# Attention-conv kernel: early Exp on ScalarE, a shorter start for each image's first block, and output normalisation redistributed over ScalarE, VectorE and GpSimd

A Trainium2 kernel in raw Bass, reviewed for correctness before it was run.

## The reference

~~~python
import numpy as np
import jax
import jax.numpy as jnp
def _softmax(x, axis=-1):
    return jax.nn.softmax(x, axis=axis)
def _gelu(x):
    return jax.nn.gelu(x, approximate=True)
def _silu(x):
    return jax.nn.silu(x)
def _sigmoid(x):
    return jax.nn.sigmoid(x)
def _layernorm(x, axis=-1, eps=1e-5):
    m = jnp.mean(x, axis=axis, keepdims=True)
    v = jnp.var(x, axis=axis, keepdims=True)
    return (x - m) / jnp.sqrt(v + eps)
def _scatter_add(tgt, idx, src, axis=0):
    return tgt.at[idx].add(src)
def _segment_sum(src, seg, n):
    return jax.ops.segment_sum(src, seg, n)
kernel_name = 'mk_conv_seq_d1_conv_nchw256_136b67'
def setup_inputs(seed: int = 0):
    np.random.seed(seed)
    _w = jnp.asarray
    def _rec_inputs():
        import jax
        import jax.numpy as jnp
        _gk = jax.random.key(seed)
        x = -0.0002928 + 1 * jax.random.normal(jax.random.fold_in(_gk, 1), (4, 256, 64, 64), jnp.float32)
        return x
    x = _rec_inputs()
    def _L0_conv_setup():
        import jax, jax.numpy as jnp
        import numpy as np
        B, C, H, W = (4, 256, 64, 64)
        CK = C // 8
        key = jax.random.key(seed)
        ks = jax.random.split(key, 9)
        s = 0.02
        return {'x': jax.random.normal(ks[0], (B, C, H, W), dtype=jnp.float32), 'Wq': jax.random.normal(ks[1], (CK, C), dtype=jnp.float32) * s, 'bq': jnp.zeros((CK,), dtype=jnp.float32), 'Wk': jax.random.normal(ks[2], (CK, C), dtype=jnp.float32) * s, 'bk': jnp.zeros((CK,), dtype=jnp.float32), 'Wv': jax.random.normal(ks[3], (C, C), dtype=jnp.float32) * s, 'bv': jnp.zeros((C,), dtype=jnp.float32), 'gamma': jnp.asarray(0.01, dtype=jnp.float32), 'Wf': jax.random.normal(ks[4], (C, 2 * C), dtype=jnp.float32) * s, 'bf': jnp.zeros((C,), dtype=jnp.float32)}
    _L0_conv_all = _L0_conv_setup()
    _L0_conv_in = {k: v for k, v in _L0_conv_all.items() if k in ('Wq', 'bq', 'Wk', 'bk', 'Wv', 'bv', 'gamma', 'Wf', 'bf', )}
    del _L0_conv_all
    return {
        "x": x,
        "L0_conv_Wq": _L0_conv_in["Wq"],
        "L0_conv_bq": _L0_conv_in["bq"],
        "L0_conv_Wk": _L0_conv_in["Wk"],
        "L0_conv_bk": _L0_conv_in["bk"],
        "L0_conv_Wv": _L0_conv_in["Wv"],
        "L0_conv_bv": _L0_conv_in["bv"],
        "L0_conv_gamma": _L0_conv_in["gamma"],
        "L0_conv_Wf": _L0_conv_in["Wf"],
        "L0_conv_bf": _L0_conv_in["bf"],
    }
def reference(x, L0_conv_Wq, L0_conv_bq, L0_conv_Wk, L0_conv_bk, L0_conv_Wv, L0_conv_bv, L0_conv_gamma, L0_conv_Wf, L0_conv_bf):
    import jax
    import jax.numpy as jnp
    def _L0_conv_ref(x, Wq, bq, Wk, bk, Wv, bv, gamma, Wf, bf):
        import jax, jax.numpy as jnp
        import numpy as np
        B, C, H, W = (4, 256, 64, 64)
        CK = C // 8
        b, c, h, w = x.shape
        n = h * w
        xf = x.reshape(b, c, n)
        q = jnp.einsum('oc,bcn->bon', Wq, xf) + bq[None, :, None]
        k = jnp.einsum('oc,bcn->bon', Wk, xf) + bk[None, :, None]
        v = jnp.einsum('oc,bcn->bon', Wv, xf) + bv[None, :, None]
        d_k = q.shape[1]
        att = jnp.einsum('bdi,bdj->bij', q, k) / jnp.sqrt(jnp.asarray(d_k, x.dtype))
        att = jax.nn.softmax(att, axis=-1)
        out = jnp.einsum('bcj,bij->bci', v, att).reshape(b, c, h, w)
        out = gamma * out
        cat = jnp.concatenate([out, x], axis=1)
        fused = jnp.einsum('oc,bchw->bohw', Wf, cat) + bf[None, :, None, None]
        return fused
    def _gn(v, G=32, eps=1e-5):
        B_, C_, H_, W_ = v.shape
        g = v.reshape(B_, G, C_ // G, H_, W_)
        m = jnp.mean(g, axis=(2, 3, 4), keepdims=True)
        s = jnp.var(g, axis=(2, 3, 4), keepdims=True)
        return ((g - m) / jnp.sqrt(s + eps)).reshape(v.shape)
    def _ln_c(v, eps=1e-6):
        m = jnp.mean(v, axis=1, keepdims=True)
        s = jnp.var(v, axis=1, keepdims=True)
        return (v - m) / jnp.sqrt(s + eps)
    def _ln_t(v, eps=1e-5):
        m = jnp.mean(v, axis=-1, keepdims=True)
        s = jnp.var(v, axis=-1, keepdims=True)
        return (v - m) / jnp.sqrt(s + eps)
    def _to_tokens(v):
        B_, C_, H_, W_ = v.shape
        return v.reshape(B_, C_, H_ * W_).transpose(0, 2, 1)
    def _from_tokens(t, like):
        B_, C_, H_, W_ = like.shape
        return t.transpose(0, 2, 1).reshape(B_, C_, H_, W_)
    x = _L0_conv_ref(x, L0_conv_Wq, L0_conv_bq, L0_conv_Wk, L0_conv_bk, L0_conv_Wv, L0_conv_bv, L0_conv_gamma, L0_conv_Wf, L0_conv_bf)
    return x
_drawn_inputs = setup_inputs
def setup_inputs(seed=0):
    import zlib
    import numpy as np
    out = dict(_drawn_inputs(seed))
    spreads = {'L0_conv_bq': (0.0, 2.0),
     'L0_conv_bk': (0.0, 2.0),
     'L0_conv_bv': (0.0, 2.0),
     'L0_conv_bf': (0.0, 0.1)}
    factors = {'L0_conv_Wq': 25.934, 'L0_conv_Wk': 25.584, 'L0_conv_Wv': 25.517}
    for name, (base, spread) in spreads.items():
        noise = np.random.default_rng([zlib.crc32(name.encode()), seed]).standard_normal(out[name].shape)
        drawn = base * np.exp(spread * noise) if base else spread * noise
        out[name] = jnp.asarray(drawn.astype(out[name].dtype))
    for name, factor in factors.items():
        out[name] = (out[name] * factor).astype(out[name].dtype)
    return out
~~~

## The kernel before

This version passed the check below.

~~~python
import concourse.bass as bass
from concourse import mybir
from contextlib import ExitStack
F32 = mybir.dt.float32
F32R = mybir.dt.float32r
ALU = mybir.AluOpType
ACT = mybir.ActivationFunctionType
AX_X = mybir.AxisListType.X
P = 128
W = 512
def attention_conv(nc, x, wkqT, wv, wf1T, wf2T, vectors, out):
    IMAGES, C_IN, N = x.shape
    CK = wkqT.shape[1] // 2
    VECTORS = vectors.shape[1]
    KT = C_IN // P
    CHUNKS = N // W
    JT = N // P
    PAIRS = JT // 2
    QT = W // P
    JC = W // P
    MAXMM = QT * CHUNKS
    R3 = 3 * CK
    RM = R3 + 2
    SCALE = float(CK) ** -0.5
    LAST = CHUNKS - 1
    PB = 4
    FIN_SLOT = 11
    IP = 4
    assert C_IN == KT * P == 2 * P and R3 == 96 and CHUNKS == 8 and PAIRS == 16
    x_v = x.rearrange("b (k p) n -> b p k n", p=P)
    out_v = out.rearrange("b (k p) n -> b p k n", p=P)
    with ExitStack() as ctx:
        def sb(name, shape, dt):
            return ctx.enter_context(nc.sbuf_tensor(name, shape, dt))
        def sem(name):
            return ctx.enter_context(nc.semaphore(name))
        keys = sb("keys", [RM, N], F32R)
        queries = sb("queries", [RM, N], F32R)
        q_stat = sb("q_stat", [R3, W], F32R)
        val_hi = sb("val_hi", [P, JT, C_IN], F32R)
        val_lo = sb("val_lo", [P, JT, C_IN], F32R)
        conv = sb("conv", [P, KT, N], F32)
        xf = sb("xf", [P, 2, KT, W], F32)
        probs = sb("probs", [P, PB, 2, W], F32)
        hi = sb("hi", [P, 2, 2, W], F32R)
        lo = sb("lo", [P, 2, 2, W], F32R)
        acc = sb("acc", [P, 2, W], F32)
        acc_sum = sb("acc_sum", [P, W], F32)
        acc_hi = sb("acc_hi", [P, W], F32R)
        acc_lo = sb("acc_lo", [P, W], F32R)
        o_raw = sb("o_raw", [P, KT, W], F32)
        part_max = sb("part_max", [P, QT, CHUNKS], F32)
        cols = sb("cols", [P, QT, RM], F32R)
        inv_sum = sb("inv_sum", [P, W], F32)
        neg_max = sb("neg_max", [P, QT, 1], F32)
        wvf_hi = sb("wvf_hi", [P, KT, C_IN], F32R)
        wvf_lo = sb("wvf_lo", [P, KT, C_IN], F32R)
        wf2_hi = sb("wf2_hi", [P, KT, C_IN], F32R)
        wf2_lo = sb("wf2_lo", [P, KT, C_IN], F32R)
        wkq_hi = sb("wkq_hi", [P, KT, 4, CK], F32R)
        wkq_lo = sb("wkq_lo", [P, KT, 4, CK], F32R)
        kq = sb("kq", [P, W], F32R)
        place_k = sb("place_k", [P, R3], F32R)
        place_q = sb("place_q", [P, R3], F32R)
        ident = sb("ident", [P, P], F32R)
        ones = sb("ones", [P, P], F32R)
        vec = sb("vec", [P, VECTORS], F32)
        bv_c, bf_c, gam = vec[:, 0:KT], vec[:, KT:2 * KT], vec[:, 2 * KT:2 * KT + 1]
        bkq = vec[:, 2 * KT + 1:2 * KT + 2]
        bias = sb("bias", [P, KT], F32)
        raw = conv[:, 0, :]
        wv_raw = raw[:, 0:512].rearrange("p (k n) -> p k n", k=KT)
        wf1_raw = raw[:, 512:1024].rearrange("p (k n) -> p k n", k=KT)
        wf2_raw = raw[:, 1024:1536].rearrange("p (k n) -> p k n", k=KT)
        wkq_raw = raw[:, 1536:1536 + KT * 2 * CK].rearrange("p (k n) -> p k n", k=KT)
        id_raw = raw[:, 1792:1920]
        ps_s = ctx.enter_context(nc.psum_tensor("ps_s", [P, 4, W], F32))
        ps_m = ctx.enter_context(nc.psum_tensor("ps_m", [P, 2, W], F32))
        ps_o = ctx.enter_context(nc.psum_tensor("ps_o", [P, KT, W], F32))
        wkq_loaded, wvf_loaded, wf2_loaded = sem("wkq_loaded"), sem("wvf_loaded"), sem("wf2_loaded")
        vec_loaded = sem("vec_loaded")
        id_zeroed = sem("id_zeroed")
        id_made = sem("id_made")
        wkq_hi_done, wf2_hi_done = sem("wkq_hi_done"), sem("wf2_hi_done")
        wkq_split, wf2_split = sem("wkq_split"), sem("wf2_split")
        w_split = sem("w_split")
        wvf_ready = sem("wvf_ready")
        wvf_hi_done = sem("wvf_hi_done")
        consts_done = sem("consts_done")
        x_loaded = [sem(f"x_loaded{i}") for i in range(2)]
        x_hi_done = sem("x_hi_done")
        x_split = sem("x_split")
        kq_ready, kq_hi_done, kq_split = sem("kq_ready"), sem("kq_hi_done"), sem("kq_split")
        k_placed, q_placed, k_out, q_out = sem("k_placed"), sem("q_placed"), sem("k_out"), sem("q_out")
        conv_ready, conv_done = sem("conv_ready"), sem("conv_done")
        v_ready, v_hi_done, v_free = sem("v_ready"), sem("v_hi_done"), sem("v_free")
        q_stat_ready = sem("q_stat_ready")
        m_ready, m_free = sem("m_ready"), sem("m_free")
        neg_max_done, cols_hi_done, cols_ready = sem("neg_max_done"), sem("cols_hi_done"), sem("cols_ready")
        rows_ready, max_rows_copied = sem("rows_ready"), sem("max_rows_copied")
        s_ready, probs_done, exp_done = sem("s_ready"), sem("probs_done"), sem("exp_done")
        p_hi_done, p_lo_done, pv_done = sem("p_hi_done"), sem("p_lo_done"), sem("pv_done")
        acc_done, acc_folded = sem("acc_done"), sem("acc_folded")
        acc_hi_done, acc_lo_done = sem("acc_hi_done"), sem("acc_lo_done")
        sums0_ready = sem("sums0_ready")
        sums_ready, inv_done, last_sums_copied = sem("sums_ready"), sem("inv_done"), sem("last_sums_copied")
        o_copied0, o_copied1, o_raw_free = sem("o_copied0"), sem("o_copied1"), sem("o_raw_free")
        o_scaled, finished = sem("o_scaled"), sem("finished")
        stored = [sem(f"stored{i}") for i in range(CHUNKS)]
        def span(n):
            return bass.ds(n * W, W)
        def snap(eng, value):
            return value if isinstance(value, int) else eng.snap(value)
        def images(eng, project, attend, finish_last):
            def project_image(b, first):
                project(b, 0, 0, None if first else 0, False)
                project(b, 0, 1, None if first else 1, False)
                with eng.Fori(1, CHUNKS // 2 - 1) as c2:
                    project(b, c2, 0, None, False)
                    project(b, c2, 1, None, False)
                project(b, CHUNKS // 2 - 1, 0, None, False)
                project(b, CHUNKS // 2 - 1, 1, None, True)
            def attend_image(b, last_image):
                attend(b, 0, True, False, last_image)
                with eng.Fori(1, LAST) as n:
                    attend(b, n, False, False, last_image)
                attend(b, LAST, False, True, last_image)
            project_image(0, True)
            with eng.Fori(0, IMAGES - 1) as b:
                attend_image(b, False)
                project_image(b + 1, False)
            attend_image(IMAGES - 1, True)
            finish_last(IMAGES * CHUNKS)
        block = ctx.enter_context(nc.Block())
        @block.sync
        def _(sp):
            def load(b, c):
                sp.dma_start(xf[:, c % 2], x_v[bass.ds(b, 1), :, :, c * W:(c + 1) * W].rearrange(
                    "b p k n -> p (b k) n")).then_inc(x_loaded[c % 2], 16)
            def store(b, n):
                sp.wait_ge(finished, b * CHUNKS + (n + 2))
                sp.dma_start(out_v[bass.ds(b, 1), :, :, n * W:(n + 1) * W].rearrange("b p k n -> p (b k) n"),
                             conv[:, :, n * W:(n + 1) * W]).then_inc(stored[n], 16)
            for c in range(CHUNKS):
                if c >= 2:
                    sp.wait_ge(x_split, c - 1)
                load(0, c)
                if c == 0:
                    sp.dma_start(vec[:], vectors).then_inc(vec_loaded, 16)
            with sp.Fori(0, IMAGES - 1) as b:
                stores = {0: (0, 1), 2: range(2, LAST), LAST: (LAST,)}
                for c in range(CHUNKS):
                    for n in stores.get(c, ()):
                        store(b, n)
                    sp.wait_ge(x_split, b * CHUNKS + (CHUNKS + c - 1))
                    sp.wait_ge(stored[c], b * 16 + 16)
                    load(b + 1, c)
            for n in range(CHUNKS):
                store(IMAGES - 1, n)
            for n in range(CHUNKS):
                sp.wait_ge(stored[n], 16 * IMAGES)
        @block.tensor
        def _(pe):
            def fold_weights():
                pe.wait_ge(wvf_loaded, 32)
                pe.wait_ge(vec_loaded, 16)
                for ct in range(KT):
                    for k in range(KT):
                        nc.tensor.matmul(ps_o[:, ct, 0:C_IN], wv_raw[:, k, ct * P:(ct + 1) * P], wf1_raw[:, k, :],
                                         start=(k == 0), stop=(k == KT - 1))
                for ot in range(KT):
                    for k in range(KT):
                        last = nc.tensor.matmul(ps_m[:, ot, 0:1], wf1_raw[:, k, ot * P:(ot + 1) * P], bv_c[:, k:k + 1],
                                                start=(k == 0), stop=(k == KT - 1))
                last.then_inc(wvf_ready, 1)
            def product3(dst, a_hi, a_lo, b_hi, b_lo, halfway=None):
                terms = [(a, b, k) for k in range(KT) for a, b in ((a_hi, b_hi), (a_hi, b_lo), (a_lo, b_hi))]
                for i, (a, b, k) in enumerate(terms):
                    if i == len(terms) // 2 and halfway:
                        halfway()
                    last = nc.tensor.matmul(dst, a(k), b(k), start=(i == 0), stop=(i == len(terms) - 1))
                return last
            def max_scores(B, k):
                i, c = k % QT, k // QT
                pe.wait_ge(m_free, B * MAXMM + k + 1)
                nc.tensor.matmul(ps_m[:, k % 2], q_stat[:, i * P:(i + 1) * P], keys[0:R3, c * W:(c + 1) * W],
                                 start=True, stop=True).then_inc(m_ready, 1)
            def project(b, c2, p, finishing, last_chunk):
                c = c2 * 2 + p
                C = snap(pe, b * CHUNKS + c)
                xh = lambda k: hi[:, p, k, :]
                xl = lambda k: lo[:, p, k, :]
                def project_kq():
                    product3(ps_s[:, 0], lambda k: wkq_hi[:, k], lambda k: wkq_lo[:, k], xh, xl).then_inc(kq_ready, 1)
                def place_kq():
                    pe.wait_ge(kq_split, C + 1)
                    nc.tensor.matmul(ps_s[0:R3, 0], place_k[:], kq[:], start=True, stop=True).then_inc(k_placed, 1)
                    nc.tensor.matmul(ps_s[0:R3, 1], place_q[:], kq[:], start=True, stop=True).then_inc(q_placed, 1)
                def convolve(ot, halfway=None):
                    product3(ps_s[:, 2 + ot], lambda k: wf2_hi[:, k, ot * P:(ot + 1) * P],
                             lambda k: wf2_lo[:, k, ot * P:(ot + 1) * P], xh, xl, halfway).then_inc(conv_ready, 1)
                def project_values(j):
                    if j % 2 == 0:
                        pe.wait_ge(v_free, C * 2 + (j // 2 + 1))
                    last = product3(ps_o[:, j // 2, (j % 2) * C_IN:(j % 2 + 1) * C_IN],
                                    lambda k: hi[:, p, k, j * P:(j + 1) * P], lambda k: lo[:, p, k, j * P:(j + 1) * P],
                                    lambda k: wvf_hi[:, k], lambda k: wvf_lo[:, k])
                    if j % 2:
                        last.then_inc(v_ready, 1)
                def max_scores_0(j):
                    if j == 0:
                        pe.wait_ge(k_out, C + 1)
                        pe.wait_ge(q_stat_ready, b * (CHUNKS + 1) + 1)
                    pe.wait_ge(m_free, b * (CHUNKS * MAXMM) + (c * QT + (j + 1)))
                    nc.tensor.matmul(ps_m[:, j % 2], q_stat[:, j * P:(j + 1) * P], keys[0:R3, span(c)],
                                     start=True, stop=True).then_inc(m_ready, 1)
                pe.wait_ge(x_split, C + 1)
                if last_chunk:
                    project_kq()
                    convolve(0)
                    convolve(1, place_kq)
                    max_scores_0(0)
                    max_scores_0(1)
                    project_values(0)
                    max_scores_0(2)
                    max_scores_0(3)
                    project_values(1)
                    project_values(2)
                    turn_columns(b * CHUNKS)
                    project_values(3)
                    pe.wait_ge(q_out, C + 1)
                    pe.wait_ge(max_rows_copied, b * CHUNKS + 1)
                    scores(0, 0)
                    pe.wait_ge(conv_done, C * 2 + 2)
                    scores(0, 1)
                    return
                very_first = isinstance(C, int) and C == 0
                if very_first:
                    pe.wait_ge(wkq_split, 1)
                project_kq()
                if very_first:
                    fold_weights()
                    pe.wait_ge(wf2_split, 1)
                convolve(0)
                if finishing == 0:
                    sum_probs(b * CHUNKS)
                convolve(1, place_kq)
                if very_first:
                    pe.wait_ge(w_split, 1)
                if finishing == 0:
                    pe.wait_ge(o_copied0, b * CHUNKS)
                    pe.wait_ge(o_copied1, b * CHUNKS)
                for j in range(JC):
                    project_values(j)
                    if j == JC - 1:
                        pe.wait_ge(q_out, C + 1)
                        pe.wait_ge(conv_done, C * 2 + 2)
                    if j == 1 and finishing == 0:
                        pe.wait_ge(last_sums_copied, b)
                    max_scores_0(j)
            def turn_columns(B):
                pe.wait_ge(cols_ready, B + 1)
                for i in range(QT):
                    last = nc.tensor.matmul(ps_m[0:RM, 0, i * P:(i + 1) * P], cols[:, i, :], ident[:],
                                            start=True, stop=True)
                last.then_inc(rows_ready, 1)
            def sum_probs(B):
                pe.wait_ge(acc_lo_done, B)
                nc.tensor.matmul(ps_m[:, 1], ones[:], acc_hi[:], start=True, stop=False)
                nc.tensor.matmul(ps_m[:, 1], ones[:], acc_lo[:], start=False, stop=True).then_inc(sums_ready, 1)
            def scores(n, t):
                for h in range(2):
                    j = 2 * t + h
                    last = nc.tensor.matmul(ps_s[:, 2 * (t % 2) + h], keys[:, j * P:(j + 1) * P], queries[:, span(n)],
                                            start=True, stop=True)
                last.then_inc(s_ready, 1)
            def attend(b, n, first, last_block, last_image):
                B = snap(pe, b * CHUNKS + n)
                for t in range(PAIRS):
                    if not first and t == FIN_SLOT:
                        if not last_block:
                            pe.wait_ge(m_free, B * MAXMM + (2 * MAXMM + 2))
                        sum_probs(B)
                    if t == FIN_SLOT + 1 and not last_block:
                        turn_columns(B + 1)
                    if not first and t == FIN_SLOT + 4:
                        pe.wait_ge(inv_done, B * IP)
                    lead = {c: [(v, hi, h, c) for h in range(2) for v in (val_hi, val_lo)] for c in range(KT)}
                    trail = {c: [(val_hi, lo, h, c) for h in range(2)] for c in range(KT)}
                    if t < PAIRS - 1:
                        terms = lead[0] + lead[1] + trail[0] + trail[1]
                    else:
                        terms = lead[0] + trail[0] + lead[1] + trail[1]
                    after_lead = max(i for i, term in enumerate(terms) if term[1] is hi) + 1
                    if t == 0 and not last_block:
                        pe.wait_ge(q_stat_ready, b * (CHUNKS + 1) + (n + 2))
                        max_scores(B + 1, 0)
                        max_scores(B + 1, 1)
                    pe.wait_ge(p_hi_done, B * PAIRS + (t + 1))
                    if t == 0 and first:
                        pe.wait_ge(v_free, b * (2 * CHUNKS) + (2 * CHUNKS + 2))
                    elif t == 0:
                        pe.wait_ge(o_copied0, B)
                    for i, (v, p, h, c) in enumerate(terms):
                        if p is lo and terms[i - 1][1] is hi:
                            pe.wait_ge(p_lo_done, B * PAIRS + (t + 1))
                        if i == after_lead:
                            if t < PAIRS - 2:
                                scores(n, t + 2)
                            elif not last_block:
                                if t == PAIRS - 2:
                                    pe.wait_ge(max_rows_copied, B + 2)
                                scores(n + 1, t + 2 - PAIRS)
                        if t == 0 and i == len(lead[0]) and not first:
                            pe.wait_ge(o_copied1, B)
                        last = nc.tensor.matmul(ps_o[:, c], v[:, 2 * t + h, c * P:(c + 1) * P], p[:, t % 2, h, :],
                                                start=(t == 0 and i in (0, len(lead[0]))),
                                                stop=(t == PAIRS - 1 and i in (5, 11)))
                        if t == PAIRS - 1 and i == 5:
                            last.then_inc(sums0_ready, 1)
                        if i == len(terms) - 1:
                            last.then_inc(pv_done, 1)
                        k = 3 * t + i // 4
                        if not last_block and i % 4 == 1 and k < MAXMM and k > 1:
                            max_scores(B + 1, k)
            def finish_last(B):
                sum_probs(B)
            images(pe, project, attend, finish_last)
        @block.scalar
        def _(act):
            act.dma_start(wkq_raw, wkqT.rearrange("(k p) n -> p k n", p=P)).then_inc(wkq_loaded, 16)
            act.dma_start(wv_raw, wv.rearrange("(k p) n -> p k n", p=P)).then_inc(wvf_loaded, 16)
            act.dma_start(wf1_raw, wf1T.rearrange("(k p) n -> p k n", p=P)).then_inc(wvf_loaded, 16)
            act.dma_start(wf2_raw, wf2T.rearrange("(k p) n -> p k n", p=P)).then_inc(wf2_loaded, 16)
            act.wait_ge(wkq_loaded, 16)
            nc.scalar.activation(wkq_hi[:].rearrange("p k (r u) c -> p k r (u c)", r=2),
                                 wkq_raw.unsqueeze(2).broadcast_to((P, KT, 2, 2 * CK)), ACT.Copy).then_inc(wkq_hi_done, 1)
            def split_x(C, p, k, reused):
                act.wait_ge(x_loaded[p], k * 16)
                if reused:
                    act.wait_ge(v_ready, C * 2 - 2)
                nc.scalar.activation(hi[:, p], xf[:, p], ACT.Copy).then_inc(x_hi_done, 1)
            def project(b, c2, p, finishing, last_chunk):
                c = c2 * 2 + p
                C = snap(act, b * CHUNKS + c)
                if isinstance(C, int) and C == 0:
                    split_x(0, 0, 1, False)
                    act.wait_ge(wf2_loaded, 16)
                    nc.scalar.activation(wf2_hi[:], wf2_raw, ACT.Copy).then_inc(wf2_hi_done, 1)
                if finishing == 0:
                    split_acc(b * CHUNKS)
                act.wait_ge(kq_ready, C + 1)
                if isinstance(C, int) and C == 0:
                    act.wait_ge(vec_loaded, 16)
                nc.scalar.activation(kq[:], ps_s[:, 0], ACT.Identity, bias=bkq).then_inc(kq_hi_done, 1)
                if isinstance(C, int) and C == 0:
                    act.wait_ge(wvf_ready, 1)
                    nc.scalar.activation(wvf_hi[:], ps_o[:, :, 0:C_IN], ACT.Copy).then_inc(wvf_hi_done, 1)
                    act.wait_ge(w_split, 1)
                def keys_out():
                    act.wait_ge(k_placed, C + 1)
                    nc.scalar.activation(keys[0:R3, span(c)], ps_s[0:R3, 0], ACT.Copy).then_inc(k_out, 1)
                def conv_out(ot):
                    act.wait_ge(conv_ready, C * 2 + (ot + 1))
                    nc.scalar.activation(conv[:, ot, span(c)], ps_s[:, 2 + ot], ACT.Identity,
                                         bias=bias[:, ot:ot + 1]).then_inc(conv_done, 1)
                if finishing == 0:
                    act.wait_ge(sums_ready, b * CHUNKS)
                    nc.scalar.activation(inv_sum[:], ps_m[:, 1], ACT.Copy).then_inc(last_sums_copied, 1)
                if last_chunk:
                    conv_out(0)
                    keys_out()
                    conv_out(1)
                else:
                    if finishing == 0:
                        act.wait_ge(pv_done, b * (CHUNKS * PAIRS))
                    split_x(C + 1, 1 - p, b * (CHUNKS // 2) + (c2 + p) + 1, not (isinstance(c, int) and c == 0))
                    conv_out(0)
                    keys_out()
                    conv_out(1)
                for h in range(2):
                    act.wait_ge(v_ready, C * 2 + (h + 1))
                    nc.scalar.activation(val_hi[:, bass.ds(c * JC + 2 * h, 2), :],
                                         ps_o[:, h].rearrange("p (j c) -> p j c", j=2), ACT.Copy).then_inc(v_hi_done, 1)
                if last_chunk:
                    exp(b * CHUNKS, 0, None)
                    exp(b * CHUNKS, 1, None)
            def exp(B, t, pool_count):
                banks = ps_s[:, 2 * (t % 2):2 * (t % 2) + 2]
                act.wait_ge(s_ready, B * PAIRS + (t + 1))
                nc.scalar.activation(hi[:, t % 2], banks, ACT.Exp, scale=SCALE).then_inc(p_hi_done, 1)
                if pool_count is not None:
                    act.wait_ge(acc_done, pool_count)
                nc.scalar.activation(probs[:, t % PB], banks, ACT.Exp, scale=SCALE).then_inc(probs_done, 1)
                nc.scalar.activation(banks, banks, ACT.Exp, scale=SCALE).then_inc(exp_done, 1)
            def added(B, t):
                return B * (PAIRS - 1) + max(t, 1)
            def copy_sums(B):
                act.wait_ge(sums0_ready, B)
                act.wait_ge(finished, B)
                nc.scalar.activation(o_raw[:, 0], ps_o[:, 0], ACT.Copy).then_inc(o_copied0, 1)
            def split_acc(B):
                act.wait_ge(acc_folded, B)
                nc.scalar.activation(acc_hi[:], acc_sum[:], ACT.Copy).then_inc(acc_hi_done, 1)
            def attend(b, n, first, last_block, last_image):
                B = snap(act, b * CHUNKS + n)
                for t in range(PAIRS):
                    if t == 2 and not first:
                        split_acc(B)
                    if t == PAIRS - 1:
                        if last_block and not last_image:
                            act.wait_ge(pv_done, B * PAIRS + (PAIRS - 1))
                            split_x(B + 1, 0, b * (CHUNKS // 2) + (CHUNKS // 2 + 1), False)
                        copy_sums(B + 1)
                    ahead = t + 2
                    if ahead < PB:
                        exp(B, ahead, None if first else B * (PAIRS - 1) + (ahead + 1 - PB))
                    elif ahead < PAIRS:
                        exp(B, ahead, added(B, ahead - PB))
                    elif not last_block:
                        exp(B + 1, ahead - PAIRS, added(B, ahead - PB))
            images(act, project, attend, split_acc)
        @block.vector
        def _(dve):
            dve.wait_ge(wkq_hi_done, 1)
            nc.vector.tensor_tensor(wkq_lo[:].rearrange("p k (r u) c -> p k r (u c)", r=2),
                                    wkq_raw.unsqueeze(2).broadcast_to((P, KT, 2, 2 * CK)),
                                    wkq_hi[:].bitcast(F32).rearrange("p k (r u) c -> p k r (u c)", r=2),
                                    ALU.subtract).then_inc(wkq_split, 1)
            def setup_constants():
                dve.wait_ge(id_made, 1)
                nc.vector.tensor_copy(ident[:], id_raw)
                for g, (from_k, from_q) in enumerate([(0, 1), (0, 3), (2, 1)]):
                    s = slice(g * CK, (g + 1) * CK)
                    nc.vector.tensor_copy(place_k[:, s], id_raw[:, from_k * CK:(from_k + 1) * CK])
                    nc.vector.tensor_copy(place_q[:, s], id_raw[:, from_q * CK:(from_q + 1) * CK])
                nc.vector.memset(ones[:].bitcast(F32), 1.0)
                nc.vector.memset(cols[:].bitcast(F32), 0.0)
                nc.vector.memset(keys[R3:RM, :].bitcast(F32), 1.0)
            def setup_wf2():
                dve.wait_ge(wf2_hi_done, 1)
                nc.vector.tensor_tensor(wf2_lo[:], wf2_raw, wf2_hi[:].bitcast(F32), ALU.subtract).then_inc(wf2_split, 1)
            def setup_values():
                dve.wait_ge(wvf_hi_done, 1)
                nc.vector.tensor_tensor(wvf_lo[:], ps_o[:, :, 0:C_IN], wvf_hi[:].bitcast(F32), ALU.subtract)
                nc.vector.scalar_tensor_tensor(bias[:], ps_m[:, :, 0], gam, bf_c, ALU.mult, ALU.add).then_inc(w_split, 1)
            dve.sem_inc(v_free, 2)
            dve.sem_inc(m_free, 2)
            def split_x(C, p):
                dve.wait_ge(x_hi_done, C + 1)
                nc.vector.tensor_tensor(lo[:, p], xf[:, p], hi[:, p].bitcast(F32), ALU.subtract).then_inc(x_split, 1)
            def chunk_max(B, i, c):
                dve.wait_ge(m_ready, B * MAXMM + (c * QT + (i + 1)))
                nc.vector.reduce_max(part_max[:, i, bass.ds(c, 1)], ps_m[:, i % 2], AX_X).then_inc(m_free, 1)
            def project(b, c2, p, finishing, last_chunk):
                c = c2 * 2 + p
                C = snap(dve, b * CHUNKS + c)
                def kq_lo():
                    dve.wait_ge(kq_hi_done, C + 1)
                    tail = kq[2 * CK:4 * CK]
                    nc.vector.scalar_tensor_tensor(tail, ps_s[2 * CK:4 * CK, 0], bkq[2 * CK:4 * CK], tail.bitcast(F32),
                                                   ALU.add, ALU.subtract).then_inc(kq_split, 1)
                def queries_out():
                    dve.wait_ge(q_placed, C + 1)
                    nc.vector.tensor_copy(queries[0:R3, span(c)], ps_s[0:R3, 1]).then_inc(q_out, 1)
                def values_lo(h):
                    dve.wait_ge(v_hi_done, C * 2 + (h + 1))
                    split_v(c, h)
                if last_chunk:
                    kq_lo()
                    queries_out()
                    chunk_max(b * CHUNKS, 0, c)
                    chunk_max(b * CHUNKS, 1, c)
                    chunk_max(b * CHUNKS, 2, c)
                    chunk_max(b * CHUNKS, 3, c)
                    max_columns(b * CHUNKS)
                    copy_max_rows(b * CHUNKS, 0)
                    set_q_stat(1)
                    values_lo(0)
                    values_lo(1)
                    split_p(b * CHUNKS, 0)
                    return
                if isinstance(C, int) and C == 0:
                    split_x(0, 0)
                    setup_wf2()
                    setup_constants()
                if finishing == 0:
                    copy_sums(b * CHUNKS)
                    split_acc(b * CHUNKS)
                kq_lo()
                if isinstance(C, int) and C == 0:
                    setup_values()
                queries_out()
                if isinstance(c, int) and c == 0:
                    dve.wait_ge(q_out, C + 1)
                    set_q_stat(0)
                split_x(C + 1, 1 - p)
                chunk_max(b * CHUNKS, 0, c)
                chunk_max(b * CHUNKS, 1, c)
                if finishing is not None:
                    invert_copied_sums(b, 2 * finishing)
                values_lo(0)
                chunk_max(b * CHUNKS, 2, c)
                if finishing is not None:
                    invert_copied_sums(b, 2 * finishing + 1)
                chunk_max(b * CHUNKS, 3, c)
                values_lo(1)
                if finishing == 1:
                    scale_sums(b * CHUNKS)
            def split_v(c, h):
                j2 = bass.ds(c * JC + 2 * h, 2)
                nc.vector.tensor_tensor(val_lo[:, j2, :], ps_o[:, h].rearrange("p (j c) -> p j c", j=2),
                                        val_hi[:, j2, :].bitcast(F32), ALU.subtract).then_inc(v_free, 1)
            def split_p(B, t):
                dve.wait_ge(exp_done, B * PAIRS + (t + 1))
                nc.vector.tensor_tensor(lo[:, t % 2], ps_s[:, 2 * (t % 2):2 * (t % 2) + 2],
                                        hi[:, t % 2].bitcast(F32), ALU.subtract).then_inc(p_lo_done, 1)
            def split_acc(B):
                dve.wait_ge(acc_hi_done, B)
                nc.vector.tensor_tensor(acc_lo[:], acc_sum[:], acc_hi[:].bitcast(F32), ALU.subtract).then_inc(acc_lo_done, 1)
            def set_q_stat(n):
                nc.vector.tensor_copy(q_stat[:], queries[0:R3, span(n)].bitcast(F32)).then_inc(q_stat_ready, 1)
            def max_columns(B):
                dve.wait_ge(m_free, B * MAXMM + (MAXMM + 2))
                nc.vector.tensor_reduce(neg_max[:], part_max[:], AX_X, ALU.max, negate=True).then_inc(neg_max_done, 1)
                dve.wait_ge(neg_max_done, B + 1)
                nc.vector.tensor_copy(cols[:, :, R3:R3 + 1], neg_max[:]).then_inc(cols_hi_done, 1)
                dve.wait_ge(cols_hi_done, B + 1)
                nc.vector.tensor_tensor(cols[:, :, R3 + 1:R3 + 2], neg_max[:], cols[:, :, R3:R3 + 1].bitcast(F32),
                                        ALU.subtract).then_inc(cols_ready, 1)
            def invert_copied_sums(b, i):
                dve.wait_ge(last_sums_copied, b)
                s = slice(i * (W // IP), (i + 1) * (W // IP))
                nc.vector.reciprocal(inv_sum[:, s], inv_sum[:, s]).then_inc(inv_done, 1)
            def invert_sums(B, parts):
                dve.wait_ge(sums_ready, B)
                for i in parts:
                    s = slice(i * (W // IP), (i + 1) * (W // IP))
                    nc.vector.reciprocal(inv_sum[:, s], ps_m[:, 1, s]).then_inc(inv_done, 1)
            def copy_max_rows(B, n):
                dve.wait_ge(rows_ready, B + 1)
                nc.vector.tensor_copy(queries[R3:RM, span(n)], ps_m[R3:RM, 0]).then_inc(max_rows_copied, 1)
            def scale_sums(B):
                dve.wait_ge(o_copied0, B)
                dve.wait_ge(o_copied1, B)
                dve.wait_ge(inv_done, B * IP)
                nc.vector.scalar_tensor_tensor(o_raw[:], o_raw[:], gam[:, 0:1],
                                               inv_sum[:].unsqueeze(1).broadcast_to((P, KT, W)),
                                               ALU.mult, ALU.mult).then_inc(o_scaled, 1)
            def copy_sums(B):
                dve.wait_ge(pv_done, B * PAIRS)
                dve.wait_ge(finished, B)
                nc.vector.tensor_copy(o_raw[:, 1], ps_o[:, 1]).then_inc(o_copied1, 1)
            def attend(b, n, first, last_block, last_image):
                B = snap(dve, b * CHUNKS + n)
                for t in range(PAIRS):
                    if t == 0 and not first:
                        copy_sums(B)
                    if t == FIN_SLOT and not last_block:
                        max_columns(B + 1)
                    if t == FIN_SLOT and not first:
                        invert_sums(B, range(0, 2))
                    if t == FIN_SLOT + 1 and not last_block:
                        copy_max_rows(B + 1, n + 1)
                    if t == FIN_SLOT + 1 and not first:
                        invert_sums(B, range(2, 3))
                    if t == FIN_SLOT + 2 and not first:
                        invert_sums(B, range(3, 4))
                        scale_sums(B)
                    if t == PAIRS - 1 and not last_block:
                        set_q_stat((n + 2) % CHUNKS)
                    ks = [k for k in (3 * t, 3 * t + 1, 3 * t + 2) if k < MAXMM and not last_block]
                    for k in ks[:2]:
                        chunk_max(B + 1, k % QT, k // QT)
                    if t < PAIRS - 1 or not last_block:
                        if t > 0 or not first:
                            dve.wait_ge(pv_done, B * PAIRS + t)
                        split_p(B, t + 1)
                    for k in ks[2:]:
                        chunk_max(B + 1, k % QT, k // QT)
                    if t == 2 and not first:
                        split_acc(B)
                    if t == PAIRS - 1 and last_block and not last_image:
                        split_x(B + 1, 0)
            def finish_last(B):
                copy_sums(B)
                split_acc(B)
                invert_sums(B, range(IP))
                scale_sums(B)
            images(dve, project, attend, finish_last)
        @block.gpsimd
        def _(pool):
            nc.gpsimd.memset(id_raw, 0.0).then_inc(id_zeroed, 1)
            pool.wait_ge(id_zeroed, 1)
            nc.gpsimd.affine_select(out=id_raw, in_=id_raw, compare_op=ALU.not_equal, fill=1.0, base=0,
                                    pattern=[[-1, P]], channel_multiplier=1).then_inc(id_made, 1)
            pool.sem_inc(finished, 1)
            def add(B, t):
                pool.wait_ge(probs_done, B * PAIRS + (t + 1))
                if t == 1:
                    nc.gpsimd.tensor_tensor(acc[:], probs[:, 0], probs[:, 1], ALU.add).then_inc(acc_done, 1)
                else:
                    pool.wait_ge(acc_done, B * (PAIRS - 1) + (t - 1))
                    nc.gpsimd.tensor_tensor(acc[:], acc[:], probs[:, t % PB], ALU.add).then_inc(acc_done, 1)
            def finish(B, n):
                pool.wait_ge(o_scaled, B)
                nc.gpsimd.tensor_tensor(conv[:, :, span(n)], conv[:, :, span(n)], o_raw[:], ALU.add).then_inc(finished, 1)
            def project(b, c2, p, finishing, last_chunk):
                if finishing == 0:
                    finish(b * CHUNKS, LAST)
            def attend(b, n, first, last_block, last_image):
                B = snap(pool, b * CHUNKS + n)
                if first:
                    add(B, 1)
                for t in range(PAIRS):
                    if t == FIN_SLOT + 2 and not first:
                        finish(B, n - 1)
                    if t == PAIRS - 2:
                        pool.wait_ge(acc_done, B * (PAIRS - 1) + (PAIRS - 1))
                        nc.gpsimd.tensor_tensor(acc_sum[:], acc[:, 0], acc[:, 1], ALU.add).then_inc(acc_folded, 1)
                    if t < PAIRS - 2:
                        add(B, t + 2)
                    elif not last_block and t == PAIRS - 1:
                        pool.wait_ge(acc_folded, B + 1)
                        add(B + 1, 1)
            images(pool, project, attend, lambda B: finish(B, LAST))
def kernel(**inputs):
    import numpy as np
    import concourse.bacc as bacc
    from concourse.bass_utils import run_bass_kernel_spmd
    x = np.asarray(inputs["x"])
    images, c, h, w = x.shape
    arg = {name.removeprefix("L0_conv_"): np.asarray(a) for name, a in inputs.items()}
    vectors = np.zeros((P, 2 * (c // P) + 2), np.float32)
    vectors[:, 0:c // P] = arg["bv"].reshape(-1, P).T
    vectors[:, c // P:2 * (c // P)] = arg["bf"].reshape(-1, P).T
    vectors[:, -2] = arg["gamma"]
    vectors[:, -1] = np.concatenate([arg["bk"], arg["bq"], arg["bk"], arg["bq"]])
    arrays = {
        "x": x.reshape(images, c, h * w),
        "wkqT": np.concatenate([arg["Wk"], arg["Wq"]]).T,
        "wv": arg["Wv"],
        "wf1T": arg["Wf"][:, :c].T, "wf2T": arg["Wf"][:, c:].T,
        "vectors": vectors,
    }
    arrays = {name: np.ascontiguousarray(a) for name, a in arrays.items()}
    nc = bacc.Bacc("TRN2", target_bir_lowering=False, num_devices=1)
    args = [nc.dram_tensor(name, a.shape, mybir.dt.from_np(a.dtype), kind="ExternalInput").ap()
            for name, a in arrays.items()]
    out = nc.dram_tensor("out", (images, c, h * w), F32, kind="ExternalOutput").ap()
    attention_conv(nc, *args, out)
    result = run_bass_kernel_spmd(nc, [arrays], core_ids=[0])
    return result.results[0]["out"].reshape(images, c, h, w)
~~~

## The change

The change trims ScalarE and VectorE work at image boundaries. ScalarE runs a tiny Exp during start-up so the function is resident early, and the first probability pair of each image drops its third Exp because VectorE takes the residual from `probs` in SBUF. Gamma moves into the two copies of the attention output out of PSUM, so normalisation becomes a plain multiply. GpSimd does that multiply for the last block of each image but the final one, and VectorE adds the kernel's very last block itself.

~~~diff
--- before.py
+++ after.py
@@ -331,8 +331,10 @@
             act.dma_start(wkq_raw, wkqT.rearrange("(k p) n -> p k n", p=P)).then_inc(wkq_loaded, 16)
             act.dma_start(wv_raw, wv.rearrange("(k p) n -> p k n", p=P)).then_inc(wvf_loaded, 16)
             act.dma_start(wf1_raw, wf1T.rearrange("(k p) n -> p k n", p=P)).then_inc(wvf_loaded, 16)
             act.dma_start(wf2_raw, wf2T.rearrange("(k p) n -> p k n", p=P)).then_inc(wf2_loaded, 16)
+            act.wait_ge(id_made, 1)
+            nc.scalar.activation(inv_sum[:, 0:1], id_raw[:, 0:1], ACT.Exp)
             act.wait_ge(wkq_loaded, 16)
             nc.scalar.activation(wkq_hi[:].rearrange("p k (r u) c -> p k r (u c)", r=2),
                                  wkq_raw.unsqueeze(2).broadcast_to((P, KT, 2, 2 * CK)), ACT.Copy).then_inc(wkq_hi_done, 1)
             def split_x(C, p, k, reused):
@@ -382,9 +384,13 @@
                     act.wait_ge(v_ready, C * 2 + (h + 1))
                     nc.scalar.activation(val_hi[:, bass.ds(c * JC + 2 * h, 2), :],
                                          ps_o[:, h].rearrange("p (j c) -> p j c", j=2), ACT.Copy).then_inc(v_hi_done, 1)
                 if last_chunk:
-                    exp(b * CHUNKS, 0, None)
+                    B = b * CHUNKS
+                    act.wait_ge(s_ready, B * PAIRS + 1)
+                    nc.scalar.activation(hi[:, 0], ps_s[:, 0:2], ACT.Exp, scale=SCALE).then_inc(p_hi_done, 1)
+                    nc.scalar.activation(probs[:, 0], ps_s[:, 0:2], ACT.Exp, scale=SCALE).then_inc(probs_done, 1)
+                    act.sem_inc(exp_done, 1)
                     exp(b * CHUNKS, 1, None)
             def exp(B, t, pool_count):
                 banks = ps_s[:, 2 * (t % 2):2 * (t % 2) + 2]
                 act.wait_ge(s_ready, B * PAIRS + (t + 1))
@@ -397,9 +403,9 @@
                 return B * (PAIRS - 1) + max(t, 1)
             def copy_sums(B):
                 act.wait_ge(sums0_ready, B)
                 act.wait_ge(finished, B)
-                nc.scalar.activation(o_raw[:, 0], ps_o[:, 0], ACT.Copy).then_inc(o_copied0, 1)
+                nc.scalar.activation(o_raw[:, 0], ps_o[:, 0], ACT.Identity, scale=gam).then_inc(o_copied0, 1)
             def split_acc(B):
                 act.wait_ge(acc_folded, B)
                 nc.scalar.activation(acc_hi[:], acc_sum[:], ACT.Copy).then_inc(acc_hi_done, 1)
             def attend(b, n, first, last_block, last_image):
@@ -473,13 +479,14 @@
                     chunk_max(b * CHUNKS, 1, c)
                     chunk_max(b * CHUNKS, 2, c)
                     chunk_max(b * CHUNKS, 3, c)
                     max_columns(b * CHUNKS)
+                    values_lo(0)
                     copy_max_rows(b * CHUNKS, 0)
                     set_q_stat(1)
-                    values_lo(0)
                     values_lo(1)
-                    split_p(b * CHUNKS, 0)
+                    dve.wait_ge(probs_done, b * CHUNKS * PAIRS + 1)
+                    nc.vector.tensor_tensor(lo[:, 0], probs[:, 0], hi[:, 0].bitcast(F32), ALU.subtract).then_inc(p_lo_done, 1)
                     return
                 if isinstance(C, int) and C == 0:
                     split_x(0, 0)
                     setup_wf2()
@@ -504,10 +511,8 @@
                 if finishing is not None:
                     invert_copied_sums(b, 2 * finishing + 1)
                 chunk_max(b * CHUNKS, 3, c)
                 values_lo(1)
-                if finishing == 1:
-                    scale_sums(b * CHUNKS)
             def split_v(c, h):
                 j2 = bass.ds(c * JC + 2 * h, 2)
                 nc.vector.tensor_tensor(val_lo[:, j2, :], ps_o[:, h].rearrange("p (j c) -> p j c", j=2),
                                         val_hi[:, j2, :].bitcast(F32), ALU.subtract).then_inc(v_free, 1)
@@ -543,15 +548,14 @@
             def scale_sums(B):
                 dve.wait_ge(o_copied0, B)
                 dve.wait_ge(o_copied1, B)
                 dve.wait_ge(inv_done, B * IP)
-                nc.vector.scalar_tensor_tensor(o_raw[:], o_raw[:], gam[:, 0:1],
-                                               inv_sum[:].unsqueeze(1).broadcast_to((P, KT, W)),
-                                               ALU.mult, ALU.mult).then_inc(o_scaled, 1)
+                nc.vector.tensor_tensor(o_raw[:], o_raw[:], inv_sum[:].unsqueeze(1).broadcast_to((P, KT, W)),
+                                        ALU.mult).then_inc(o_scaled, 1)
             def copy_sums(B):
                 dve.wait_ge(pv_done, B * PAIRS)
                 dve.wait_ge(finished, B)
-                nc.vector.tensor_copy(o_raw[:, 1], ps_o[:, 1]).then_inc(o_copied1, 1)
+                nc.vector.tensor_scalar(o_raw[:, 1], ps_o[:, 1], gam, None, ALU.mult).then_inc(o_copied1, 1)
             def attend(b, n, first, last_block, last_image):
                 B = snap(dve, b * CHUNKS + n)
                 for t in range(PAIRS):
                     if t == 0 and not first:
@@ -586,8 +590,12 @@
                 copy_sums(B)
                 split_acc(B)
                 invert_sums(B, range(IP))
                 scale_sums(B)
+                dve.wait_ge(o_scaled, B)
+                dve.wait_ge(finished, B)
+                nc.vector.tensor_tensor(conv[:, :, span(LAST)], conv[:, :, span(LAST)], o_raw[:],
+                                        ALU.add).then_inc(finished, 1)
             images(dve, project, attend, finish_last)
         @block.gpsimd
         def _(pool):
             nc.gpsimd.memset(id_raw, 0.0).then_inc(id_zeroed, 1)
@@ -606,9 +614,15 @@
                 pool.wait_ge(o_scaled, B)
                 nc.gpsimd.tensor_tensor(conv[:, :, span(n)], conv[:, :, span(n)], o_raw[:], ALU.add).then_inc(finished, 1)
             def project(b, c2, p, finishing, last_chunk):
                 if finishing == 0:
-                    finish(b * CHUNKS, LAST)
+                    B = b * CHUNKS
+                    pool.wait_ge(o_copied0, B)
+                    pool.wait_ge(o_copied1, B)
+                    pool.wait_ge(inv_done, B * IP)
+                    nc.gpsimd.tensor_tensor(o_raw[:], o_raw[:], inv_sum[:].unsqueeze(1).broadcast_to((P, KT, W)),
+                                            ALU.mult).then_inc(o_scaled, 1)
+                    finish(B, LAST)
             def attend(b, n, first, last_block, last_image):
                 B = snap(pool, b * CHUNKS + n)
                 if first:
                     add(B, 1)
@@ -622,9 +636,9 @@
                         add(B, t + 2)
                     elif not last_block and t == PAIRS - 1:
                         pool.wait_ge(acc_folded, B + 1)
                         add(B + 1, 1)
-            images(pool, project, attend, lambda B: finish(B, LAST))
+            images(pool, project, attend, lambda B: None)
 def kernel(**inputs):
     import numpy as np
     import concourse.bacc as bacc
     from concourse.bass_utils import run_bass_kernel_spmd
~~~

## The check

The check is the build for the chip, then a run in the instruction-level simulator with its race detector on. The run must end, and the outputs must be finite and agree with the reference within bounds. The ways it can end:

A. it passes
B. a data race: two accesses to the same memory (SBUF, PSUM or DRAM) that nothing orders, a PSUM bank conflict among them
C. a semaphore race: a wait that different increments can meet, or an increment or clear that is not ordered with a wait and can change what the wait sees
D. deadlock or hang: instructions wait on each other for ever, whether the build finds the cycle, the simulator stops, or the run times out
E. NaN or inf turns up in an output or on the way
F. wrong values: finite, but they differ from the reference by more than the check allows
G. a read of memory that was never written or still holds another tile's data, or an access out of bounds
H. the build refuses the kernel: no space, an operand or instruction that the hardware rules do not allow, or a check of the builder such as low-precision accumulation
I. the chip stops the program with an error

## The review, before the run

Constants: IMAGES=4, CHUNKS=8, PAIRS=16, IP=4.

**1. Skipped in-place Exp, pair 0 of each image.**
- VectorE now computes `probs[:, 0] - hi[:, 0]` after `dve.wait_ge(probs_done, b * CHUNKS * PAIRS + 1)`. ScalarE writes `hi` before `probs`, so this wait covers both. The values equal the old PSUM copy.
- PE reuses banks 0-1 of `ps_s` in `scores(n, 2)`, after `p_lo_done >= 16B+1`. That follows `probs_done`, hence both ScalarE reads of the banks.
- VectorE is a new reader of `probs[:, 0]`. The next writer is `exp(B, 4)`, behind `s_ready >= 16B+5`. PE issues those scores only after `p_lo_done >= 16B+3`. Closed.
- `hi[:, 0]` is rewritten by `exp(B, 2)`, behind `s_ready >= 16B+3`, which needs `p_lo_done >= 16B+1`. Closed.
- `act.sem_inc(exp_done, 1)` is no completion signal for the activations in front of it. No wait uses 16B+1: the first is `split_p(B, 1)` at 16B+2, which also needs the attached increment of `exp(B, 1)`. The count stays at 16 per block, and earlier increments are ordered through `p_lo_done` and `s_ready`.

**2. `o_scaled` now has two producers.**
- VectorE makes 7 increments per image and GpSimd makes one at each of three boundaries. `finish_last` adds one: 28+3+1=32, matching `dve.wait_ge(o_scaled, B)`.
- At the first boundary GpSimd has already waited for 7 in `finish(7, 6)`, then raises it to 8.
- VectorE's ninth follows `copy_sums(9)`, which waits `finished >= 9`. That is the completion of GpSimd's `finish(8, LAST)`, which itself waited for 8. The increments cannot swap.

**3. `inv_sum` and `o_raw` at the boundary.**
- GpSimd waits for both copies and `inv_done >= 32`: 28 from blocks 1-7 plus four from `invert_copied_sums` over chunks 0 and 1.
- The next VectorE write to `inv_sum` is at FIN_SLOT of block 9, after `finished >= 9`. Both next `o_raw` writers also wait `finished >= 9`.
- The multiply and the following add on GpSimd are separated by the `o_scaled` wait in `finish`.
- No cycle: chunks 0-1 need nothing from this GpSimd work. Only the store of chunk 7 and its later reload do.

**4. `finished` now has two producers.** It starts at 1, and GpSimd brings it to 32. VectorE waits for 32 before its add raises it to 33, and the last store waits for 24+9=33. GpSimd's final callback is empty, so nothing is added twice. `conv` span 7 of the last image was written by ScalarE long before, ordered through `conv_done` and the later scores.

**5. Moved `values_lo(0)`.** It needs `v_ready` from `project_values(1)`, which PE issues before `turn_columns`. The fourth max matmul needs only `chunk_max` 1, which precedes it on VectorE. `project_values(2)` uses the other `ps_o` bank and its `v_free` target is already met. No cycle. The total of 16 `v_free` increments per image is unchanged.

**6. Early Exp.** `id_made` orders it after `affine_select`. `id_raw` lies at columns 1792:1920, clear of the weight loads ending at 1664, and holds only 0 and 1. It scribbles on `inv_sum[:, 0:1]`. That column is first overwritten by VectorE after `sums_ready >= 1`, which depends on later ScalarE completions. ScalarE itself overwrites `id_raw` in chunk 3, behind its wait for `kq_ready`, which follows the Exp through `wkq_hi_done`, VectorE's `wkq_split` and PE.

**7. Gamma, shapes and operands.** Both halves get gamma exactly once, and it is gone from `scale_sums`. The order (o·gamma)·inverse is as before. The Trainium skill's "ScalarE: Activation LUTs" allows a per-partition scale pointer. ScalarE waited on `vec_loaded` in chunk 0, and VectorE inherits that through `kq_hi_done`. GpSimd touches only SBUF, as "PSUM — Partial Sum Buffer" requires. Broadcast shapes are [P, 2, 512] throughout, and no buffer is added.

**Least trust:** the bare `act.sem_inc(exp_done, 1)` and the two-producer semaphores, should the detector be stricter than happens-before ordering. The counts and ordering chains still hold.

Chances: A 86%, B 4%, C 3%, D 2%, E 0.5%, F 1.5%, G 0.5%, H 2%, I 0.5%.

Forecast: A.

## The result

The version passed the check.

## An earlier try

An earlier version of this change failed with a data race:

~~~text
PsumBankConflict: PSUM bank conflict (core 0): Activation READ(ps_s) and the earlier DVE READ(ps_s) both use PSUM bank 0, partitions 0-31, and nothing orders them: the earlier instruction is DVE instruction #93 and engine Activation is only synchronized with DVE instructions through #90. Two engines may not access one 2048-byte PSUM bank within the same 32-partition quadrant at the same time, reads included and whether or not their bytes overlap (here partitions 0-127 on DVE and 0-127 on Activation): the bank is one single-ported RAM per partition and the hardware does not arbitrate. On trn2 the NEFF runs to completion and NRT reports TRAINIUM_NC_ERROR_TYPE_PSUM_COLLISION (NRT_EXEC_COMPLETED_WITH_ERR, code 1004), a colliding read can return corrupted data and a colliding Activation or DVE write is mostly dropped; measured for every pairing of a PE write, an Activation read or write and a DVE read or write in one block, clean across quadrants and across banks. Order the two with a semaphore wait, or put them on different banks. (neuron-cc's scheduler fences such pairs, in a pass concourse does not run; Tile serializes the accesses to each PSUM bank.)
[cut]
~~~

From that version to this one:

~~~diff
--- before.py
+++ after.py
@@ -305,8 +305,6 @@
                         if p is lo and terms[i - 1][1] is hi:
                             pe.wait_ge(p_lo_done, B * PAIRS + (t + 1))
                         if i == after_lead:
-                            if t == 0 and first:
-                                pe.wait_ge(probs_done, B * PAIRS + 1)
                             if t < PAIRS - 2:
                                 scores(n, t + 2)
                             elif not last_block:
@@ -390,9 +388,8 @@
                     B = b * CHUNKS
                     act.wait_ge(s_ready, B * PAIRS + 1)
                     nc.scalar.activation(hi[:, 0], ps_s[:, 0:2], ACT.Exp, scale=SCALE).then_inc(p_hi_done, 1)
-                    nc.scalar.activation(ps_s[:, 0:2], ps_s[:, 0:2], ACT.Exp, scale=SCALE).then_inc(exp_done, 1)
-                    act.wait_ge(exp_done, B * PAIRS + 1)
-                    nc.scalar.activation(probs[:, 0], ps_s[:, 0:2], ACT.Copy).then_inc(probs_done, 1)
+                    nc.scalar.activation(probs[:, 0], ps_s[:, 0:2], ACT.Exp, scale=SCALE).then_inc(probs_done, 1)
+                    act.sem_inc(exp_done, 1)
                     exp(b * CHUNKS, 1, None)
             def exp(B, t, pool_count):
                 banks = ps_s[:, 2 * (t % 2):2 * (t % 2) + 2]
@@ -487,7 +484,8 @@
                     copy_max_rows(b * CHUNKS, 0)
                     set_q_stat(1)
                     values_lo(1)
-                    split_p(b * CHUNKS, 0)
+                    dve.wait_ge(probs_done, b * CHUNKS * PAIRS + 1)
+                    nc.vector.tensor_tensor(lo[:, 0], probs[:, 0], hi[:, 0].bitcast(F32), ALU.subtract).then_inc(p_lo_done, 1)
                     return
                 if isinstance(C, int) and C == 0:
                     split_x(0, 0)
~~~

## Which parts matter

Each of these was run through the same check:

- the change without its part at lines 386 to 401 (from `exp(b * CHUNKS, 0, None)`) of the kernel before: failed with a data race ("PsumBankConflict: PSUM bank conflict (core 0): PE WRITE(ps_s) and the earlier Activation WRITE(ps_s) both use PSUM bank 0, partitions 0-31, and nothing orders them: the earlier instruction is Activation instruction #67 and engine PE is only synchronized with Activation instructions through #66. Two engines may not access one 2048-byte PSUM bank within the same 32-partition quadrant at the same time, reads included and whether or not their bytes overlap (here partitions 0-127 on Activation and 0-127 on PE): the bank is one single-ported RAM per partition ")
- the change without its part at lines 553 to 590 (from `nc.vector.tensor_copy(o_raw[:, 1], ps_o[:, 1]).then_inc(o_copied1, 1)`) of the kernel before: deadlocked ("DeadlockException: Deadlock detected! / simulate(): machine quiescent with 5 timeline(s) still parked — deadlock: /   core 0 I-227: parked on SemWait { wait: SyncWait { sync_type: semaphore, id: 156, ant_name: Some("finished"), wait_mode: sem_ge_imm, wait_value: Some(33), wait_reg: None }, receive_overhead_ns: 0 }")
- the change without its part at lines 610 to 626 (from `finish(b * CHUNKS, LAST)`) of the kernel before: deadlocked ("DeadlockException: Deadlock detected! / simulate(): machine quiescent with 7 timeline(s) still parked — deadlock: /   core 0 I-2300: parked on SemWait { wait: SyncWait { sync_type: semaphore, id: 123, ant_name: Some("k_out"), wait_mode: sem_ge_reg, wait_value: None, wait_reg: Some("PE_tmp_2262") }, receive_overhead_ns: 12 }")

## Why

**Pair 0 of each image (PSUM banks 0-1 of `ps_s`).** ScalarE now only reads these banks. It writes `hi[:, 0]`, then `probs[:, 0]` with `.then_inc(probs_done, 1)`. VectorE waits `dve.wait_ge(probs_done, b * CHUNKS * PAIRS + 1)` and subtracts from SBUF, so it no longer touches the banks. PE waits `pe.wait_ge(p_lo_done, B * PAIRS + (t + 1))` before `scores(n, 2)` overwrites them. With 8 leading terms, both that wait and `after_lead` fall at i = 8, the wait first. The chain is therefore ScalarE's last read, `probs_done`, VectorE, `p_lo_done`, PE's write.

Two runs decide this place:
- The earlier try posted `exp_done` on the in-place Exp and then copied `ps_s` to `probs`. `split_p` waited only for `exp_done`, so VectorE's read stood beside ScalarE's copy. The tool stopped on "Activation READ(ps_s) and the earlier DVE READ(ps_s)": two reads of one bank.
- With lines 386 to 401 left out, the old `exp` keeps its third, in-place Exp after `probs_done`, and VectorE leaves early. `p_lo_done` then no longer covers that Exp. The tool reports "PE WRITE(ps_s) and the earlier Activation WRITE(ps_s)". So dropping that Exp and moving VectorE to `probs_done` belong together.

**`exp_done`.** `act.sem_inc(exp_done, 1)` keeps the count at 16 per block. The first wait of an image's first block is `split_p(B, 1)` at 16B+2. That value also needs the increment attached to `exp(B, 1)`, so the bare increment vouches for no data. Leaving it out would make every later wait at least one short; not run.

**`finished`.** It starts at 1. GpSimd adds 7 per image and one at each of three boundaries: 1 + 28 + 3 = 32. VectorE waits for 32 and makes it 33, which SP's last store needs (24 + 9). With lines 553 to 590 left out, SP comes in its final loop to `store(3, 7)`. VectorE's `finish_last` ends at `scale_sums`, and GpSimd's last callback is empty. Nobody is left to raise the count, and the tool shows a wait on `finished` for 33.

**`o_scaled`.** VectorE makes 28 increments in the blocks, GpSimd three, and `finish_last` one: 32. The producers cannot swap at the first boundary: GpSimd has waited for 7 in `finish(7, 6)`, and the ninth increment, VectorE's eighth, follows `copy_sums(9)`, which waits `finished >= 9`. With lines 610 to 626 left out, nobody makes the eighth increment:
- GpSimd, at the start of image 1's projection, stops at `pool.wait_ge(o_scaled, B)` with B = 8, so `finished` stays at 8.
- SP, before `load(1, 7)`, stops in `store(0, 7)`, which needs 9.
- ScalarE, in chunk 6 of image 1, comes to `split_x` before `keys_out` and waits for the missing load.
- PE, in the same chunk, comes to `pe.wait_ge(k_out, C + 1)`.

The wait printed first is on `k_out`, which fits. The links between are read from the code.

**Boundary multiply.** At the first boundary GpSimd waits for both copies and `inv_done >= 32`. The next writers of `o_raw` wait `finished >= 9`, so they follow its add.

**Not settled.** The early Exp, the moved `values_lo(0)` and the slimmer `scale_sums` were not left out one by one. Gamma in the two copies fell inside the removed ranges, but those runs stopped for other reasons. That gamma counts exactly once rests on the code and the final pass. Whether the kernel became faster is not shown.

## On a chip

The Trainium skill's "ScalarE: Activation LUTs" says that the chip evaluates Exp from a table and measures it as off by up to 165 ULP for inputs in [1,2), so the chip's own values still need a comparison. Nothing shown settles whether the small Exp at the start saves a table load, or what the boundary work on GpSimd costs in time.

## The review in hindsight

The forecast was right. The step nearest to the data races seen in other versions was section 1: it followed banks 0-1 from "both ScalarE reads of the banks" through `probs_done` and `p_lo_done` to `scores(n, 2)`. In the earlier try VectorE did not wait for ScalarE's last read of the banks, and in the first left-out run the chain did not cover ScalarE's last write. Section 4's count of 32 and 33 for `finished`, and section 2's count of `o_scaled`, match the two deadlocks seen when a part was missing. Section 3's remark that chunk 7's store and later reload depend on GpSimd's boundary work fits the third run, which printed a wait on `k_out` first. Its "Only" holds for the projection: `copy_sums(9)` in the later blocks also waits for that work, as section 2 says.

The ranking can be set beside the other runs. "Least trust" named the bare `act.sem_inc(exp_done, 1)` and the two-producer semaphores. The runs bear out the counts, since missing producers deadlocked, but both data races, in versions other than the one reviewed, lay in the PSUM banks of `ps_s`, which the review had rightly closed for this version and did not name there. The bare increment caused no failure in any run.

## What to carry to other kernels

When one pass over a PSUM bank is dropped or reordered, list every engine that still touches the bank. Check that the semaphore each next user waits on comes after the last access, reads included: one run here failed on two reads. When a step moves to another engine, add up each counting semaphore over all trips and both producers, up to the largest value any wait asks for. A deadlock report may print a wait several links away from the missing increment, so walk back from it, wait by wait, to the increment that each one needs.
